# A change to a kernel

A Trainium2 kernel in raw Bass. Each change is traced through the code before it is run; then its result is given, and at the end why.

## The inputs

From the reference program:

~~~python
kernel_name = 'mk_recurrent_d1_jaxref_r4_087aae'
_drawn_inputs = setup_inputs
def setup_inputs(seed: int=0):
    np.random.seed(seed)
    _w = jnp.asarray
    def _L0_attn_setup():
        import jax, jax.numpy as jnp
        import numpy as np
        import math
        EPS_LN = 1e-05
        SCALE = 16.0
        def layer_norm(x, g):
            mean = jnp.mean(x, axis=-1, keepdims=True)
            var = jnp.var(x, axis=-1, keepdims=True)
            return (x - mean) * jax.lax.rsqrt(var + EPS_LN) * g
        def l2norm(t):
            n = jnp.linalg.norm(t, axis=-1, keepdims=True)
            return t / jnp.maximum(n, 1e-12)
        key = jax.random.key(seed)
        ks = jax.random.split(key, 4)
        b, n, dim, h, dh = (4, 512, 256, 8, 64)
        inner = h * dh
        x = jax.random.normal(ks[0], (b, n, dim), dtype=jnp.float32)
        Wq = jax.random.normal(ks[1], (dim, inner), dtype=jnp.float32) * dim ** (-0.5)
        Wkv = jax.random.normal(ks[2], (dim, 2 * dh), dtype=jnp.float32) * dim ** (-0.5)
        Wout = jax.random.normal(ks[3], (inner, dim), dtype=jnp.float32) * inner ** (-0.5)
        norm_g = jnp.ones((dim,), dtype=jnp.float32)
        out_norm_g = jnp.ones((dim,), dtype=jnp.float32)
        return {'x': x, 'norm_g': norm_g, 'Wq': Wq, 'Wkv': Wkv, 'Wout': Wout, 'out_norm_g': out_norm_g}
    _L0_attn_in = _L0_attn_setup()
    def _L0_ffn_setup():
        import jax, jax.numpy as jnp
        import numpy as np
        TOP_K = 2
        CAP_FACTOR = 1.25
        def _gelu(x):
            return 0.5 * x * (1.0 + jnp.tanh(jnp.sqrt(2.0 / jnp.pi) * (x + 0.044715 * x ** 3)))
        key = jax.random.key(seed)
        ks = jax.random.split(key, 6)
        B, S, D, F, E = (4, 512, 256, 1024, 8)
        return {'hidden_states': jax.random.normal(ks[0], (B, S, D), dtype=jnp.float32), 'wr': jax.random.normal(ks[1], (E, D), dtype=jnp.float32) * 0.02, 'w1': jax.random.normal(ks[2], (E, D, F), dtype=jnp.float32) * 0.02, 'b1': jnp.zeros((E, F), dtype=jnp.float32), 'w2': jax.random.normal(ks[3], (E, F, D), dtype=jnp.float32) * 0.02, 'b2': jnp.zeros((E, D), dtype=jnp.float32)}
    _L0_ffn_in = _L0_ffn_setup()
    _d = {'L0_attn_x': _L0_attn_in['x'], 'L0_attn_norm_g': _L0_attn_in['norm_g'], 'L0_attn_Wq': _L0_attn_in['Wq'], 'L0_attn_Wkv': _L0_attn_in['Wkv'], 'L0_attn_Wout': _L0_attn_in['Wout'], 'L0_attn_out_norm_g': _L0_attn_in['out_norm_g'], 'L0_ffn_wr': _L0_ffn_in['wr'], 'L0_ffn_w1': _L0_ffn_in['w1'], 'L0_ffn_b1': _L0_ffn_in['b1'], 'L0_ffn_w2': _L0_ffn_in['w2'], 'L0_ffn_b2': _L0_ffn_in['b2']}
    _x0 = _d['L0_attn_x']
    _d['L0_attn_x'] = jax.random.normal(jax.random.fold_in(jax.random.key(seed), 1), (4, 2048, 256), dtype=_x0.dtype)
    del _x0
    return _d
def setup_inputs(seed=0):
    import zlib
    import numpy as np
    out = dict(_drawn_inputs(seed))
    spreads = {'L0_attn_norm_g': (1.0, 0.583),
     'L0_attn_out_norm_g': (1.0, 0.6),
     'L0_ffn_b1': (0.0, 0.573),
     'L0_ffn_b2': (0.0, 0.1)}
    factors = {}
    for name, (base, spread) in spreads.items():
        noise = np.random.default_rng([zlib.crc32(name.encode()), seed]).standard_normal(out[name].shape)
        drawn = base * np.exp(spread * noise) if base else spread * noise
        out[name] = jnp.asarray(drawn.astype(out[name].dtype))
    for name, factor in factors.items():
        out[name] = (out[name] * factor).astype(out[name].dtype)
    return out
~~~

## The kernel

This version passes the check below. Parts that the changes do not touch are left out, as marked.

~~~python
from contextlib import ExitStack
import numpy as np
import concourse.bass as bass
from concourse import mybir
F32 = mybir.dt.float32
F16 = mybir.dt.float16
BF16 = mybir.dt.bfloat16
I32 = mybir.dt.int32
ALU = mybir.AluOpType
ACT = mybir.ActivationFunctionType
AX = mybir.AxisListType.X
P = 128
GT = 4
# ... lines 14 to 21 left out
class Queue:
    def __init__(self, engine):
        self.engine, self.passed = engine, {}
    def wait_ge(self, sem, value):
        if value > self.passed.get(id(sem), 0):
            self.engine.wait_ge(sem, value)
            self.passed[id(sem)] = value
# ... lines 29 to 31 left out
    def at(self, slot):
        while self.now < slot:
            yield
# ... lines 35 to 39 left out
class Ring:
    def __init__(self, banks):
        self.banks = [(b, None) for b in banks]
    def take(self, sem, value):
        bank, free = self.banks.pop(0)
        self.banks.append((bank, (sem, value)))
        return bank, free
def build_program(nc, x, norm_g, Wq, Wkv, Wout, out_norm_g, wr, w1, b1, w2, b2, out):
    B, S, D = x.shape
    INNER = Wq.shape[1]
    DH = Wkv.shape[1] // 2
    H = INNER // DH
    E, _, F = w1.shape
    T = B * S
    NT = T // P
    GP = GT * P
    NG = NT // GT
    BG = S // GP
    KB = S // P
    DC = D // P
# ... lines 60 to 71 left out
    CUT = (XG + 1) * STEPS + BEHIND
# ... lines 73 to 93 left out
    xn_turned, k_turned, q_turned, o_turned_rows = [
# ... lines 95 to 113 left out
    weighed_in = [[] for _ in slots]
    for at, (kind, a, b) in enumerate(slots):
        if kind == "att":
            place["scores", a] = at
            if b is not None:
                place["weigh", b] = at - b % 2
                weighed_in[at - b % 2].append(b)
        else:
            place[kind, a, b] = at
    def first_step(g):
        return STEPS * g + (BEHIND if g > XG else 0)
    def steps_to(g):
        return first_step(g) + STEPS + BEHIND
# ... lines 127 to 135 stand in the diff
    BY_PE = (XG, NG - 1)
    O_SPLIT, O_TURN, O_PROJECT = [], [], []
    for t in range(NT):
        g, j = divmod(t, GT)
        if g in BY_PE:
            at = experts_at + 4 * j if g == XG else place["post", 0, 0] + 1 + 6 * j
            O_SPLIT.append(at + 1)
# ... lines 143 to 153 stand in the diff
    SCATTER_AT = R_AT + 44
    W_AT = [R_AT + 46, R_AT + 62] + [place["hidden", NQ * (e - 1), 0] + 14 for e in range(2, E)]
    def by_pe(t_id):
        return GT * sum(g < t_id // GT for g in BY_PE) + (t_id % GT if t_id // GT in BY_PE else 0)
    def halves(n):
        late = n >= CUT
        for i in range(2):
            at = n - BEHIND * i - (CUT if late else 0)
            if 0 <= at < (NG - XG - 1 if late else XG + 1) * STEPS:
                g, rest = divmod(at, STEPS)
                yield i, g + (XG + 1 if late else 0), 2 * (rest // KB) + i, rest % KB
    def columns(n):
        active = [i for i, _, _, _ in halves(n)]
        return slice(active[0] * BANK, (active[-1] + 1) * BANK)
    def last_step(hh):
        g, h = divmod(hh, H)
        return first_step(g) + h // 2 * KB + KB - 1 + BEHIND * (h % 2)
    with ExitStack() as ctx:
        def sb(name, shape, dt):
            return ctx.enter_context(nc.sbuf_tensor(name, shape, dt))
        def sem(name):
            return ctx.enter_context(nc.semaphore(name))
# ... lines 176 to 183 left out
        banks = [ctx.enter_context(nc.psum_tensor(f"bank{i}", [P, BANK], F32)) for i in range(4)]
# ... lines 185 to 188 left out
        ident16 = sb("ident16", [P, P], F16)
# ... lines 190 to 212 left out
        s_hl = [sb(f"s_hl{i}", [P, GT, 2, D], F16) for i in range(2)]
# ... lines 214 to 216 left out
        xT_out = sb("xT_out", [P, 2 * DC, GP], F16)
# ... lines 218 to 222 left out
        khl = sb("khl", [P, GT, 2, 2, DH], F16)
# ... lines 224 to 226 left out
        qhl = sb("qhl", [P, H // 2, 2, 2, DH], F16)
        q_his, q_los = qhl[:, :, 0, :, :], qhl[:, :, 1, :, :]
        xT = sb("xT", [P, 2 * DC, S], F16)
        kT = [sb(f"kT{i}", [P, 2, S], F16) for i in range(2)]
        vhl_row = [sb(f"vhl{i}", [P, KB * VW], BF16) for i in range(2)]
        vhl = [v[:, :].rearrange("p (k w) -> p k w", k=KB) for v in vhl_row]
        qT = [sb(f"qT{i}", [P, H, GP], F16) for i in range(2)]
# ... lines 234 to 264 left out
        def xT_of(g):
            return xT[:, :, g * GP:(g + 1) * GP] if g < BG else xT_out[:, :, :]
# ... lines 267 to 275 left out
        m1, m2, best_key, dd, den, _, pk, kk = [vecs[:, i * NT:(i + 1) * NT] for i in range(8)]
        trash = [trash_v[:, k * NT:(k + 1) * NT] for k in range(TOP_K)]
        mask16 = work(w2_hl[1], 4)[3].bitcast(BF16).rearrange("p t e -> p (t e)")[:, 0:NT * E]
        small_loaded, g_loaded, out_g_loaded = sem("small_loaded"), sem("g_loaded"), sem("out_g_loaded")
        pool_const, dve_const = sem("pool_const"), sem("dve_const")
        small_turned, small_copied = sem("small_turned"), sem("small_copied")
        raw_loaded = [sem(f"raw_loaded{i}") for i in range(2)]
        wr_split, wr_left, zero_made = sem("wr_split"), sem("wr_left"), sem("zero_made")
        weights_hi, weights_lo = sem("weights_hi"), sem("weights_lo")
# ... lines 285 to 294 stand in the diff
        q_projected, q_copied, q_squared, q_sum, q_var, q_rstd, q_scaled, q_hi, q_lo, q_stored, qT_loaded = [
            sem(n) for n in ("q_projected", "q_copied", "q_squared", "q_sum", "q_var", "q_rstd", "q_scaled",
                             "q_hi", "q_lo", "q_stored", "qT_loaded")]
        scored, exped, lowed, half_weighed, weighed = [sem(n) for n in (
            "scored", "exped", "lowed", "half_weighed", "weighed")]
        head_inv, divided = sem("head_inv"), sem("divided")
        o_hi, o_lo, o_turned, oT_copied, oT_loaded, o_projected, o_stat, o_aggr, o_var, o_rstd = [
            sem(n) for n in ("o_hi", "o_lo", "o_turned", "oT_copied", "oT_loaded", "o_projected", "o_stat", "o_aggr",
                             "o_var", "o_rstd")]
        o_stored = [sem(f"o_stored{i}") for i in range(2)]
        s_ready = sem("s_ready")
        s_moved = [sem(f"s_moved{i}") for i in range(3)]
        routed, route_iota, route_exp, route_counted = [sem(n) for n in (
            "routed", "route_iota", "route_exp", "route_counted")]
        rows_zeroed = sem("rows_zeroed")
        rows_loaded, rows_scattered = [[sem(f"{n}{i}") for i in range(4)] for n in ("rows_loaded", "rows_scattered")]
        b2_loaded = [sem(f"b2_loaded{i}") for i in range(2)]
        xgT_loaded = [sem(f"xgT_loaded{i}") for i in range(2)]
        hidden, gelued, h_cast, h_rest = [sem(n) for n in ("hidden", "gelued", "h_cast", "h_rest")]
        expert_out, y_done = sem("expert_out"), sem("y_done")
        y_stored = [sem(f"y_stored{i}") for i in range(2)]
        c_loaded = [sem(f"c_loaded{i}") for i in range(2)]
        y_gathered = [sem(f"y_gathered{i}") for i in range(2)]
        x_again_loaded = [sem(f"x_again_loaded{i}") for i in range(2)]
        out_stored = [sem(f"out_stored{i}") for i in range(2)]
        f_first, f_both, c_tanh, c_silu, c_times, c_added = [sem(n) for n in (
# ... lines 321 to 352 left out
        where = {}
        N_ROUTE = {"prefer": 1, "base_row": 2, "trash0": 3, "trash1": 4, "gap": 16, "mask": 18, "total": 22,
# ... lines 355 to 357 left out
        def _(engine):
            pe, clock = Queue(engine), Clock()
            side = Ring(lent + side_banks)
            def small_transposes():
                bank, _ = side.take(small_copied, 2)
                where["small"] = bank
                pe.wait_ge(small_loaded, 32)
                pe.wait_ge(pool_const, 2)
                for c in range(DC):
                    nc.tensor.transpose(bank[:, c * E:(c + 1) * E], wr_sb[:, c * P:(c + 1) * P], ident32[0:E, 0:E])
                nc.tensor.transpose(bank[:, 64:64 + E * FC], b1_sb[:, :],
                                    ident32[0:E * FC, 0:E * FC]).then_inc(small_turned, 1)
# ... lines 370 to 381 stand in the diff
                        for c in range(DC):
                            at = j * 3 * E
                            t = nc.tensor.matmul(bank[:, at:at + parts * E], X[:, kind * DC + c, j * P:(j + 1) * P],
                                                 wr_parts[:, c, 0:parts, :].rearrange("p k e -> p (k e)"),
                                                 start=(j == 0 and kind == 0 and c == 0),
                                                 stop=(kind == 1 and c == DC - 1), skip_group_check=True)
                t.then_inc(s_scored, 1)
            def route():
                for k, (kind, weights) in enumerate((("total", onesb), ("counted", upto))):
                    yield from clock.at(R_AT + 20 + 3 * k)
                    bank, free = side.take(routed, N_ROUTE[kind])
                    where["route", k] = bank
                    if free:
                        pe.wait_ge(*free)
                    pe.wait_ge(dve_const, 4)
                    pe.wait_ge(routed, N_ROUTE["mask"])
                    nc.tensor.matmul(bank[:, :], weights[:, :], mask16, start=True, stop=True
# ... lines 399 to 405 stand in the diff
                gi = g % BG
                yield from clock.at(KV_AT[g])
                bank, free = side.take(kv_copied, GT * (g + 1))
                where["kv", g] = bank
                if free:
                    pe.wait_ge(*free)
                await_xT(g)
                pe.wait_ge(weights_lo, parts_to[0])
                for j in range(GT):
                    at = gi * GP + j * P
                    n = 0
                    for kind, w in ((0, wkv_hi), (0, wkv_lo), (1, wkv_hi)):
                        for c in range(DC):
                            t = nc.tensor.matmul(bank[:, j * W:(j + 1) * W], xT[:, kind * DC + c, at:at + P],
                                                 w[:, c, :], start=(j == 0 and n == 0), stop=(n == 3 * DC - 1),
# ... lines 421 to 426 stand in the diff
                yield from clock.at(Q_AT[t_id])
                bank, free = side.take(q_squared, t_id + 1)
                where["q", t_id] = bank
                if free:
                    pe.wait_ge(*free)
                await_xT(g)
                pe.wait_ge(weights_lo, parts_to[1])
                n = 0
                for kind, w in ((0, wq_hi), (0, wq_lo), (1, wq_hi)):
                    for c in range(DC):
                        t = nc.tensor.matmul(bank, xT[:, kind * DC + c, at:at + P], w[:, c, :],
# ... lines 438 to 443 stand in the diff
                if g in BY_PE:
                    turned = oT
                    yield from clock.at(O_TURN[t_id])
                    bank, free = side.take(oT_copied, by_pe(t_id) + 1)
                    where["oT", t_id] = bank
                    if free:
                        pe.wait_ge(*free)
                    pe.wait_ge(o_lo, t_id + 1)
                    pe.wait_ge(dve_const, 4)
                    view = bank.bitcast(BF16)
                    for k in range(2):
                        for c in range(IC):
                            cols = slice(c * P, (c + 1) * P)
                            part = o_rest[:, cols] if k else att_top[g % 2][:, j, cols, 1]
                            t = nc.tensor.transpose(view[:, (k * IC + c) * P:(k * IC + c + 1) * P], part,
                                                    identb[:, :])
                    t.then_inc(o_turned, 1)
                yield from clock.at(O_PROJECT[t_id])
                bank, free = side.take(s_ready, t_id + 1)
                where["o", t_id] = bank
                if free:
                    pe.wait_ge(*free)
# ... lines 466 to 471 left out
                for kind, at in ((0, 0), (0, D), (IC, 0)):
                    for c in range(IC):
                        t = nc.tensor.matmul(bank[:, 0:D], turned[:, kind + c, :], wo_hl[:, c, at:at + D],
                                             start=(n == 0), stop=(n == 3 * IC - 1))
# ... lines 476 to 484 stand in the diff
                for k_part, q_part in ((0, 0), (0, 1), (1, 0)):
                    for i, g, h, kb in halves(n):
                        into, keys = pairs[n % 2][:, i * BANK:(i + 1) * BANK], slice(kb * P, (kb + 1) * P)
                        rows = slice(i * DH, (i + 1) * DH)
                        t = nc.tensor.matmul(into, kT[g // BG % 2][rows, k_part, keys],
                                             qT[g % 2][rows, h // 2 * 2 + q_part, :],
                                             start=(k_part + q_part == 0), stop=(k_part == 1))
                t.then_inc(scored, 1)
            def weigh(n, turn):
# ... lines 494 to 501 left out
                for i, g, h, kb in halves(n):
                    b, hh = g // BG, g * H + h
                    V, bank = vhl[b % 2], acc_banks[hh % 3]
                    pe.wait_ge(v_split, BG * b + kb // GT + 1)
# ... lines 506 to 528 left out
            def first_layer(fg, f):
# ... lines 530 to 533 left out
                pe.wait_ge(xgT_loaded[fg % 2], 16 * 2 * DC * (fg // 2 + 1))
# ... lines 535 to 543 left out
            def second_layer(fg, j):
# ... lines 545 to 547 left out
                pe.wait_ge(divided, (XG + 1) * H)
# ... lines 549 to 556 left out
            def main(kind, a, b):
                if kind == "att":
                    if a == 0:
                        for bank, free in side.banks:
                            if free and any(bank is lent_bank for lent_bank in lent):
                                pe.wait_ge(*free)
# ... lines 563 to 579 left out
        def _(engine):
            act, clock = Queue(engine), Clock()
            def cast(o, i):
                return nc.scalar.activation(o, i, ACT.Copy)
            def small_copies():
                bank = where["small"]
                act.wait_ge(small_turned, 1)
                cast(wrT[:, :, :], bank[:, 0:DC * E].rearrange("p (c n) -> p c n", c=DC)).then_inc(small_copied, 1)
                cast(b1T[:, :], bank[:, 64:64 + E * FC]).then_inc(small_copied, 1)
                yield
            def weights(p):
# ... lines 591 to 596 left out
                for (a, b), hi, _, scale in piece_parts(p):
                    if scale is None:
                        cast(hi, shaped(raw[p % 2][:, a:b], hi)).then_inc(weights_hi, 1)
# ... lines 600 to 602 left out
            def statistics(g):
                i = g % 2
                xs = x_of(g)
                yield from clock.at(S_AT[g] + S_NORM[g])
                act.wait_ge(s_shift, g + 1)
                for j in range(GT):
                    if j == 2 and g >= BG:
                        yield
                    nc.scalar.activation(xs[:, j, :], xs[:, j, :], ACT.Identity, scale=rstd[:, g, 0, j:j + 1],
# ... lines 612 to 619 stand in the diff
                nc.scalar.activation(pk, dd, ACT.Exp).then_inc(route_exp, 1)
            def prepare_kv(g):
                yield from clock.at(KV_AT[g])
                act.wait_ge(kv_projected, g + 1)
                act.wait_ge(k_scaled, g)
                act.wait_ge(v_split, g)
                act.wait_ge(s_rstd, g + 1)
# ... lines 627 to 632 stand in the diff
                bank = where["q", t_id]
                act.wait_ge(q_projected, t_id + 1)
                act.wait_ge(q_scaled, t_id)
                act.wait_ge(s_rstd, g + 1)
                nc.scalar.activation(q_f[:, :, :].rearrange("p h n -> p (h n)"), bank, ACT.Copy,
                                     scale=rstd[:, g, 1, j:j + 1]).then_inc(q_copied, 1)
                act.wait_ge(q_lo, t_id)
                nc.scalar.activation(q_n[:, :, :].rearrange("p h n -> p (h n)"), bank, ACT.Square,
# ... lines 641 to 648 stand in the diff
                    yield from clock.at(O_TURN[t_id])
                    act.wait_ge(o_turned, by_pe(t_id) + 1)
                    act.wait_ge(o_projected, t_id)
                    for i in range(2):
                        act.wait_ge(o_stored[i], 16 * ((t_id - by_pe(t_id)) // 2))
                    cast(oT, where["oT", t_id].bitcast(BF16).rearrange(
                        "p (k c) -> p k c", k=2 * IC)).then_inc(oT_copied, 1)
                else:
                    u = t_id - by_pe(t_id)
                    yield from clock.at(O_SPLIT[t_id])
                    act.wait_ge(divided, H * (g + 1))
                    act.wait_ge(o_stored[u % 2], 16 * (u // 2))
                    act.wait_ge(o_projected, GT * (XG + 1) if g > XG else 0)
                    cast(o_hl[u % 2][:, 0, :], att_top[g % 2][:, j, :, 1]).then_inc(o_hi, 1)
# ... lines 663 to 674 left out
            def exponent(n):
                act.wait_ge(scored, n + 1)
# ... lines 677 to 682 left out
            def gelu(fg, f):
# ... lines 684 to 692 left out
                cast(h_hi[fg % 2][:, f, :], h_f32[k % 2]).then_inc(h_cast, 1)
# ... lines 694 to 704 left out
        def _(engine):
            dve, clock = Queue(engine), Clock()
            def constants():
                nc.vector.memset(minus_half[:, :], -0.5).then_inc(dve_const, 1)
                nc.vector.memset(h_f32[0], 0.0).then_inc(zero_made, 1)
                nc.vector.memset(onesb[:, :], 1.0).then_inc(dve_const, 1)
                dve.wait_ge(pool_const, 2)
                nc.vector.tensor_copy(ident16[:, :], ident32[:, :]).then_inc(dve_const, 1)
                nc.vector.tensor_copy(identb[:, :], ident32[:, :]).then_inc(dve_const, 1)
# ... lines 714 to 733 left out
            def statistics(g):
# ... lines 735 to 738 left out
                else:
                    dve.wait_ge(s_loaded, 16 * (g - BG + 1))
# ... lines 741 to 760 left out
                dve.wait_ge(s_normed, GT * g)
# ... lines 762 to 764 left out
                dve.wait_ge(s_hi, g + 1)
                nc.vector.tensor_tensor(s_hl[g % 2][:, :, 1, :], xs[:, :, :], s_hl[g % 2][:, :, 0, :],
                                        ALU.subtract).then_inc(s_lo, 1)
# ... lines 768 to 886 left out
            def prepare_kv(g):
                b, gi = divmod(g, BG)
# ... lines 889 to 892 left out
                dve.wait_ge(k_lo, g)
                nc.vector.tensor_tensor(k_n[:, :, :], k_f, k_f, ALU.mult).then_inc(k_sq, 1)
                if b >= 2:
                    dve.wait_ge(weighed, steps_to(BG * (b - 1) - 1))
# ... lines 897 to 906 left out
                                        ALU.mult, ALU.max).then_inc(k_var, 1)
                yield from clock.at(KV_AT[g] + 5)
                dve.wait_ge(k_rstd, g + 1)
                nc.vector.tensor_tensor(k_n[:, :, :], k_f, k_small[:, 2, :].unsqueeze(2).to_broadcast([P, GT, DH]),
# ... lines 911 to 917 stand in the diff
                                        ALU.subtract).then_inc(k_lo, 1)
            def prepare_q(t_id):
                yield from clock.at(Q_AT[t_id] + 1)
                dve.wait_ge(q_squared, t_id + 1)
                nc.vector.tensor_reduce(q_small[:, 0, :], q_n[:, :, :], AX, ALU.add).then_inc(q_sum, 1)
                dve.wait_ge(q_sum, t_id + 1)
                nc.vector.tensor_scalar(q_small[:, 1, :], q_small[:, 0, :], SCALE ** 2 / (SCALE ** 3),
                                        MIN_NORM ** 2 / SCALE ** 3, ALU.mult, ALU.max).then_inc(q_var, 1)
                yield from clock.at(Q_AT[t_id] + (5 if t_id < GT else 4))
                dve.wait_ge(q_rstd, t_id + 1)
                nc.vector.tensor_tensor(q_n[:, :, :], q_f[:, :, :],
                                        q_small[:, 2, :].unsqueeze(2).to_broadcast([P, H, DH]),
                                        ALU.mult).then_inc(q_scaled, 1)
                yield from clock.at(Q_AT[t_id] + (7 if t_id < GT else 8))
                dve.wait_ge(q_hi, t_id + 1)
                nc.vector.tensor_tensor(q_los, q_n[:, :, :].rearrange("p (a b) n -> p a b n", b=2), q_his,
                                        ALU.subtract).then_inc(q_lo, 1)
            def project_out(t_id):
# ... lines 936 to 938 left out
                dve.wait_ge(divided, H * (g + 1))
# ... lines 940 to 992 left out
            def divide(hh):
# ... lines 994 to 1000 left out
                if h == 0:
                    dve.wait_ge(o_projected, GT * (g - 1))
                    dve.wait_ge(s_hi, BG)
# ... lines 1004 to 1043 left out
        def _(engine):
            pool, clock = Queue(engine), Clock()
            def constants():
                nc.gpsimd.memset(ident32[:, :], 0.0).then_inc(pool_const, 1)
                pool.wait_ge(pool_const, 1)
                nc.gpsimd.affine_select(out=ident32[:, :], in_=ident32[:, :], compare_op=ALU.not_equal, fill=1.0,
                                        base=0, pattern=[[-1, P]], channel_multiplier=1).then_inc(pool_const, 1)
# ... lines 1051 to 1057 left out
            def statistics(g):
                yield from clock.at(S_AT[g] + (3 if g >= BG else 0))
                pool.wait_ge(dve_const, 1)
# ... lines 1061 to 1063 left out
            def route():
                yield from clock.at(R_AT)
                nc.gpsimd.iota(iota_i, [[0, NT], [-1, E]], base=E, channel_multiplier=0).then_inc(route_iota, 1)
                pool.wait_ge(routed, N_ROUTE["prefer"])
                nc.gpsimd.iota(iota_i, [[0, NT], [CAP, E]], base=0, channel_multiplier=0).then_inc(route_iota, 1)
                ii = iota_i.rearrange("p t e -> p (t e)")[:, 0:NT]
                yield
                for k in range(TOP_K):
                    pool.wait_ge(routed, N_ROUTE["trash0"] if k else N_ROUTE["base_row"])
                    nc.gpsimd.iota(ii, [[P, NT]], base=ROWS + k * T, channel_multiplier=1).then_inc(route_iota, 1)
# ... lines 1074 to 1088 left out
            def prepare_q(t_id):
                yield from clock.at(Q_AT[t_id] + 2)
                pool.wait_ge(q_var, t_id + 1)
                power(q_small[:, 2, :], q_small[:, 1, :], H).then_inc(q_rstd, 1)
# ... lines 1093 to 1114 left out
        def _(engine):
            sp, clock = Queue(engine), Clock()
# ... lines 1117 to 1124 left out
            def weights(p):
                yield from clock.at(PIECE_AT[p] - 3)
                if p >= 2:
                    sp.wait_ge(weights_lo, parts_to[p - 2])
# ... lines 1129 to 1131 left out
            def bias(e):
                yield from clock.at(max(W_AT[e], place["weigh", CUT - 1] + 1))
                sp.wait_ge(weighed, CUT)
                sp.wait_ge(y_done, GT * NQ * (e - 1))
                nc.sync.dma_start(b2_rows[e % 2], b2[e].partition_broadcast(P)).then_inc(b2_loaded[e % 2], 16)
            def statistics(g):
                if 0 < g < BG:
                    yield from clock.at((0, 0, 1, 2)[g])
                    nc.sync.dma_start(early_x[g], x_groups[g]).then_inc(early_loaded[g], 16)
                elif g >= BG:
                    yield from clock.at(S_AT[g] - 4)
                    if g > BG:
                        sp.wait_ge(s_lo, g)
                    nc.sync.dma_start(x_of(g)[:, :, :], x_groups[g]).then_inc(s_loaded, 16)
                yield from clock.at(S_AT[g] + S_STORE[g])
                sp.wait_ge(s_lo, g + 1)
# ... lines 1148 to 1176 stand in the diff
                    nc.sync.dma_start(kT[b % 2][:, k, gi * GP:(gi + 1) * GP], k_turned[g, :, k * P:(k + 1) * P],
# ... lines 1178 to 1190 stand in the diff
                        nc.sync.dma_start(qT[g % 2][:, k, :], q_turned[g, :, k * P:(k + 1) * P],
                                          transpose=True).then_inc(qT_loaded, 16)
            def zero_rows(i):
                yield from clock.at(base[0] + 3 * i)
                sp.wait_ge(zero_made, 1)
                nc.sync.dma_start(zeroed_rows[i], h_f32[0].bitcast(F16)).then_inc(rows_zeroed, 16)
            def move_rows(t):
                i = t % 4
                yield from clock.at(SCATTER_AT + 2 * t - 6)
                for k in range(2):
                    sp.wait_ge(s_stored[k], 16 * NG // 2)
                sp.wait_ge(s_scored, NG)
                sp.wait_ge(rows_scattered[i], 16 * TOP_K * (t // 4))
                nc.sync.dma_start(moving[i], xn_tiles[t]).then_inc(rows_loaded[i], 16)
            def load_routed(fg):
                yield from clock.at(max(SCATTER_AT + 2 * NT, O_PROJECT[XG * GT - 1]) + 8 if fg < 2 else
                                    place["hidden", fg - 2, FC - 1])
                for i in range(4):
                    sp.wait_ge(rows_scattered[i], 16 * TOP_K * NT // 4)
                sp.wait_ge(o_projected, XG * GT)
                sp.wait_ge(hidden, FC * (fg - 1))
# ... lines 1212 to 1214 left out
            def project_out(t_id):
                g, j = divmod(t_id, GT)
                if g not in BY_PE:
                    u = t_id - by_pe(t_id)
                    yield from clock.at(O_SPLIT[t_id] + 2)
                    sp.wait_ge(o_hi, u + 1)
                    sp.wait_ge(o_lo, t_id + 1)
                    nc.sync.dma_start(o_tiles[t_id], o_hl[u % 2][:, :, :].rearrange("p k n -> p (k n)")
                                      ).then_inc(o_stored[u % 2], 16)
                    if j == GT - 1:
                        yield from clock.at(O_TURN[t_id])
                        for i in range(2):
                            sp.wait_ge(o_stored[i], 16 * (u + 1) // 2)
# ... lines 1228 to 1231 left out
                if t_id < EARLY:
                    sp.wait_ge(s_ready, t_id + 1)
                    nc.sync.dma_start(attn_tiles[t_id], s_rows[t_id % 3][:, :]).then_inc(s_moved[t_id % 3], 16)
            def store_rows(fg):
                yield from clock.at(place["second", fg, GT - 1] + 1)
                sp.wait_ge(y_done, GT * (fg + 1))
                nc.sync.dma_start(expert_groups[fg], yout[fg % 2]
                                  ).then_inc(y_stored[fg % 2], 16)
            def combine(t_id):
                i = C_SEQ[t_id]
                yield from clock.at(C_AT[t_id])
                sp.wait_ge(expert_out, FG * GT)
                if t_id < EARLY:
                    sp.wait_ge(s_moved[t_id % 3], 16 * (t_id // 3 + 1))
                    if t_id >= 2:
                        sp.wait_ge(c_times, C_SEQ[t_id - 2] + 1)
                    nc.sync.dma_start(c_rows[t_id % 2], attn_tiles[t_id]).then_inc(c_loaded[t_id % 2], 16)
                sp.wait_ge(c_added, i - 1)
                nc.sync.dma_start(x_again[i % 2], x_tiles[t_id]).then_inc(x_again_loaded[i % 2], 16)
                yield from clock.at(C_AT[t_id] + 16)
                sp.wait_ge(c_added, i + 1)
# ... lines 1253 to 1260 left out
            for i in range(2):
                sp.wait_ge(out_stored[i], 16 * NT // 2)
_INS = ["L0_attn_x", "L0_attn_norm_g", "L0_attn_Wq", "L0_attn_Wkv", "L0_attn_Wout", "L0_attn_out_norm_g",
        "L0_ffn_wr", "L0_ffn_w1", "L0_ffn_b1", "L0_ffn_w2", "L0_ffn_b2"]
def kernel(**inputs):
# ... lines 1266 to 1269 left out
    for name in _INS:
        a = np.ascontiguousarray(inputs[name])
        arrays[f"in_{name}"] = a
        args.append(nc.dram_tensor(f"in_{name}", a.shape, mybir.dt.from_np(a.dtype), kind="ExternalInput").ap())
    shape = arrays["in_L0_attn_x"].shape
    args.append(nc.dram_tensor("out_0", shape, F32, kind="ExternalOutput").ap())
# ... lines 1276 to 1278 left out
~~~

## The check

Each version is built for the chip and then run in the instruction-level simulator with its race detector on. The run must end, and the outputs must be finite and agree with the reference within bounds. A version can fail by a data race, a semaphore race, a deadlock, NaN or inf, wrong values, a read of memory that it has not written, or a refusal by the build. The simulator fills memory that was never written with NaN and refuses most reads of bytes that still belong to an earlier tile.

## Change 1, to the kernel above

~~~diff
--- before.py
+++ after.py
@@ -127,9 +127,10 @@
     base = [place["scores", first_step(g)] for g in range(NG)]
     S_AT = [3 * g for g in range(BG)] + [base[0] + 24 * (g - BG) - 1 for g in range(BG, NG)]
     S_SHIFT, S_NORM, S_HI, S_LO, S_STORE, S_TURN, S_LOGITS = [
-        [early] * BG + [late] * (NG - BG) for early, late in ((3, 5), (4, 7), (5, 9), (6, 11), (7, 12), (9, 15), (12, 26))]
+        [early] * BG + [late] * (NG - BG) for early, late in ((3, 5), (4, 7), (5, 9), (6, 11), (9, 12), (9, 15), (12, 26))]
     KV_AT = [12 + 6 * g for g in range(BG)]
     KV_AT += [base[g - BG] + 38 for g in range(BG, NG)]
+    EARLY_K_TURN, EARLY_Q_TURN = 9, 11
     Q_AT = [12 + 6 * j for j in range(GT)]
     for t in range(GT, NT):
         Q_AT.append(max(base[0] + 1, base[t // GT - 1] + 16 * (t % GT) - 2))
@@ -143,11 +144,11 @@
             O_TURN.append(at + 4)
             O_PROJECT.append(at + 7)
         else:
-            O_SPLIT.append(base[g + 1] + 12 + 4 * j)
-            O_TURN.append(base[g + 1] + 30)
-            O_PROJECT.append(base[g + 1] + 35 + 8 * j)
+            O_SPLIT.append(base[g + 1] + 11 + 3 * j)
+            O_TURN.append(base[g + 1] + 24)
+            O_PROJECT.append(base[g + 1] + 36 + 8 * j)
     C_AT = [base[XG + 1] + 20 + 13 * t if t < EARLY else O_SPLIT[t] + 8 if t // GT in BY_PE else
-            base[t // GT + 1] + 33 + 12 * (t % GT) for t in range(NT)]
+            base[t // GT + 1] + 34 + 12 * (t % GT) for t in range(NT)]
     C_ORDER = sorted(range(NT), key=lambda t: C_AT[t])
     C_SEQ = {t: i for i, t in enumerate(C_ORDER)}
     R_AT = S_AT[-1] + S_LOGITS[-1] + 2
@@ -285,10 +286,12 @@
         s_loaded, s_stat, s_aggr, s_var, s_inv, s_var2, s_rstd, s_shift = [sem(n) for n in (
             "s_loaded", "s_stat", "s_aggr", "s_var", "s_inv", "s_var2", "s_rstd", "s_shift")]
         early_loaded = [sem(f"early_loaded{g}") for g in range(BG)]
-        s_normed, s_hi, s_lo, x_turned, s_scored, s_logits = [sem(n) for n in (
-            "s_normed", "s_hi", "s_lo", "x_turned", "s_scored", "s_logits")]
+        s_normed, s_hi, s_lo, s_turned, s_turned_copied, x_turned, s_scored, s_logits = [sem(n) for n in (
+            "s_normed", "s_hi", "s_lo", "s_turned", "s_turned_copied", "x_turned", "s_scored", "s_logits")]
         s_stored = [sem(f"s_stored{i}") for i in range(2)]
         xT_loaded, kv_projected, kv_copied = [sem(n) for n in ("xT_loaded", "kv_projected", "kv_copied")]
+        k_turned_early, kT_copied, q_turned_early, qT_copied = [
+            sem(n) for n in ("k_turned_early", "kT_copied", "q_turned_early", "qT_copied")]
         v_hi, v_split, k_sq, k_sum, k_var, k_rstd, k_scaled, k_hi, k_lo, k_stored, kT_loaded = [
             sem(n) for n in ("v_hi", "v_split", "k_sq", "k_sum", "k_var", "k_rstd", "k_scaled", "k_hi", "k_lo",
                              "k_stored", "kT_loaded")]
@@ -370,12 +373,33 @@
                 yield
             def statistics(g):
                 X = xT_of(g)
+                for half in range(2 if g < BG else 0):
+                    yield from clock.at(S_AT[g] + S_TURN[g] + half)
+                    bank, free = side.take(s_turned_copied, 2 * g + half + 1)
+                    where["xT", g, half] = bank
+                    if free:
+                        pe.wait_ge(*free)
+                    pe.wait_ge(s_lo, g + 1)
+                    pe.wait_ge(dve_const, 4)
+                    view = bank.bitcast(F16)
+                    n = 0
+                    for k in range(2):
+                        for c in range(DC):
+                            for j in range(2):
+                                t = nc.tensor.transpose(view[:, n * P:(n + 1) * P],
+                                                        s_hl[g % 2][:, 2 * half + j, k, c * P:(c + 1) * P],
+                                                        ident16[:, :])
+                                n += 1
+                    t.then_inc(s_turned, 1)
                 yield from clock.at(S_AT[g] + S_LOGITS[g])
                 bank, free = side.take(s_logits, g + 1)
                 where["logits", g] = bank
                 if free:
                     pe.wait_ge(*free)
-                pe.wait_ge(x_turned, 16 * 2 * DC * (g + 1))
+                if g < BG:
+                    pe.wait_ge(s_turned_copied, 2 * (g + 1))
+                else:
+                    pe.wait_ge(x_turned, 16 * 2 * DC * (g - BG + 1))
                 pe.wait_ge(wr_split, 3)
                 for j in range(GT):
                     for kind, parts in ((0, 3), (1, 2)):
@@ -399,7 +423,7 @@
                                      ).then_inc(route_counted, 1)
             def await_xT(g):
                 if g < BG:
-                    pe.wait_ge(x_turned, 16 * 2 * DC * (g + 1))
+                    pe.wait_ge(s_turned_copied, 2 * (g + 1))
                 else:
                     pe.wait_ge(xT_loaded, 16 * 2 * DC * (g - BG + 1))
             def prepare_kv(g):
@@ -421,6 +445,19 @@
                                                  skip_group_check=True)
                             n += 1
                 t.then_inc(kv_projected, 1)
+                if g < BG:
+                    yield from clock.at(KV_AT[g] + EARLY_K_TURN)
+                    bank, free = side.take(kT_copied, g + 1)
+                    where["kT", g] = bank
+                    if free:
+                        pe.wait_ge(*free)
+                    pe.wait_ge(k_lo, g + 1)
+                    view = bank.bitcast(F16)
+                    for k in range(2):
+                        for j in range(GT):
+                            t = nc.tensor.transpose(view[:, (k * GT + j) * P:(k * GT + j + 1) * P],
+                                                    khl[:, j, k, :, :].rearrange("p a b -> p (a b)"), ident16[:, :])
+                    t.then_inc(k_turned_early, 1)
             def prepare_q(t_id):
                 g, j = divmod(t_id, GT)
                 at = (g % BG) * GP + j * P
@@ -438,6 +475,19 @@
                                              start=(n == 0), stop=(n == 3 * DC - 1))
                         n += 1
                 t.then_inc(q_projected, 1)
+                if t_id < GT:
+                    yield from clock.at(Q_AT[t_id] + EARLY_Q_TURN)
+                    bank, free = side.take(qT_copied, t_id + 1)
+                    where["qT", t_id] = bank
+                    if free:
+                        pe.wait_ge(*free)
+                    pe.wait_ge(q_lo, t_id + 1)
+                    view = bank.bitcast(F16)
+                    for h in range(H):
+                        t = nc.tensor.transpose(view[:, h * P:(h + 1) * P],
+                                                qhl[:, h // 2, h % 2, :, :].rearrange("p a b -> p (a b)"),
+                                                ident16[:, :])
+                    t.then_inc(q_turned_early, 1)
             def project_out(t_id):
                 g, j = divmod(t_id, GT)
                 turned = oT_group[g % 2][:, :, j * P:(j + 1) * P]
@@ -476,9 +526,15 @@
                         n += 1
                 t.then_inc(o_projected, 1)
             def scores(n):
-                for _, g, _, kb in halves(n):
-                    pe.wait_ge(qT_loaded, 16 * H * (g + 1))
-                    pe.wait_ge(kT_loaded, 16 * 2 * (BG * (g // BG) + kb // GT + 1))
+                for _, g, h, kb in halves(n):
+                    if g == 0:
+                        pe.wait_ge(qT_copied, GT)
+                    else:
+                        pe.wait_ge(qT_loaded, 16 * (H * (g - 1) + 2 * (h // 2 + 1)))
+                    if g < BG:
+                        pe.wait_ge(kT_copied, kb // GT + 1)
+                    else:
+                        pe.wait_ge(kT_loaded, 16 * 2 * (BG * (g // BG - 1) + kb // GT + 1))
                 if n == CUT:
                     pe.wait_ge(gelued, FG * FC)
                 pe.wait_ge(exped, n - 1)
@@ -612,8 +668,15 @@
                                          bias=shift[:, j:j + 1]).then_inc(s_normed, 1)
                 yield from clock.at(S_AT[g] + S_HI[g])
                 act.wait_ge(s_normed, GT * (g + 1))
+                act.wait_ge(s_turned, 2 * min(g - 1, BG))
                 act.wait_ge(s_stored[i], 16 * (g // 2))
                 cast(s_hl[i][:, :, 0, :], x_of(g)[:, :, :]).then_inc(s_hi, 1)
+                for half in range(2 if g < BG else 0):
+                    yield from clock.at(S_AT[g] + S_TURN[g] + half)
+                    act.wait_ge(s_turned, 2 * g + half + 1)
+                    cast(xT_of(g)[:, :, half * 2 * P:(half + 1) * 2 * P],
+                         where["xT", g, half].bitcast(F16).rearrange("p (k c) -> p k c", k=2 * DC)
+                         ).then_inc(s_turned_copied, 1)
             def route():
                 yield from clock.at(R_AT + 13)
                 act.wait_ge(routed, N_ROUTE["gap"])
@@ -627,6 +690,11 @@
                 for j in range(GT):
                     nc.scalar.activation(kv_f[:, j, :], where["kv", g][:, j * W:(j + 1) * W], ACT.Copy,
                                          scale=rstd[:, g, 1, j:j + 1]).then_inc(kv_copied, 1)
+                if g < BG:
+                    yield from clock.at(KV_AT[g] + EARLY_K_TURN)
+                    act.wait_ge(k_turned_early, g + 1)
+                    cast(kT[0][:, :, g * GP:(g + 1) * GP], where["kT", g].bitcast(F16).rearrange(
+                        "p (k c) -> p k c", k=2)).then_inc(kT_copied, 1)
             def prepare_q(t_id):
                 g, j = divmod(t_id, GT)
                 yield from clock.at(Q_AT[t_id])
@@ -641,8 +709,14 @@
                                      scale=rstd[:, g, 1, j:j + 1]).then_inc(q_squared, 1)
                 yield from clock.at(Q_AT[t_id] + 6)
                 act.wait_ge(q_scaled, t_id + 1)
-                act.wait_ge(q_stored, 16 * t_id)
+                act.wait_ge(q_turned_early, min(t_id, GT))
+                act.wait_ge(q_stored, 16 * (t_id - GT) if t_id > GT else 0)
                 cast(q_his, q_n[:, :, :].rearrange("p (a b) n -> p a b n", b=2)).then_inc(q_hi, 1)
+                if t_id < GT:
+                    yield from clock.at(Q_AT[t_id] + EARLY_Q_TURN)
+                    act.wait_ge(q_turned_early, t_id + 1)
+                    cast(qT[0][:, :, j * P:(j + 1) * P], where["qT", t_id].bitcast(F16).rearrange(
+                        "p (h c) -> p h c", h=H)).then_inc(qT_copied, 1)
             def project_out(t_id):
                 g, j = divmod(t_id, GT)
                 if g in BY_PE:
@@ -911,7 +985,8 @@
                                         ALU.mult).then_inc(k_scaled, 1)
                 twice = k_n[:, :, :].unsqueeze(2).to_broadcast([P, GT, 2, DH])
                 dve.wait_ge(k_scaled, g + 1)
-                dve.wait_ge(k_stored, 16 * g)
+                dve.wait_ge(k_turned_early, min(g, BG))
+                dve.wait_ge(k_stored, 16 * (g - BG) if g > BG else 0)
                 nc.vector.tensor_copy(khl[:, :, 0, :, :], twice).then_inc(k_hi, 1)
                 dve.wait_ge(k_hi, g + 1)
                 nc.vector.tensor_tensor(khl[:, :, 1, :, :], twice, khl[:, :, 0, :, :],
@@ -1148,29 +1223,32 @@
                 nc.sync.dma_start(xn_groups[g], s_hl[g % 2][:, :, :, :].rearrange("p j k d -> p j (k d)")
                                   ).then_inc(s_stored[g % 2], 16)
                 yield from clock.at(S_AT[g] + S_TURN[g])
+                if g < BG:
+                    return
                 sp.wait_ge(s_stored[g % 2], 16 * (g // 2 + 1))
                 if g > BG:
                     sp.wait_ge(s_scored, g)
                 for k in range(2 * DC):
-                    nc.sync.dma_start(xT_of(g)[:, k, :], xn_turned[g, :, k * P:(k + 1) * P],
+                    nc.sync.dma_start(xT_out[:, k, :], xn_turned[g, :, k * P:(k + 1) * P],
                                       transpose=True).then_inc(x_turned, 16)
             def prepare_kv(g):
                 b, gi = divmod(g, BG)
-                if g >= BG:
-                    yield from clock.at(KV_AT[g] - 14)
-                    sp.wait_ge(s_stored[g % 2], 16 * (g // 2 + 1))
-                    sp.wait_ge(q_projected, GT * (g - BG + 1))
-                    sp.wait_ge(kv_projected, g)
-                    sp.wait_ge(s_scored, BG)
-                    for k in range(2 * DC):
-                        nc.sync.dma_start(xT[:, k, gi * GP:(gi + 1) * GP], xn_turned[g, :, k * P:(k + 1) * P],
-                                          transpose=True).then_inc(xT_loaded, 16)
+                if g < BG:
+                    return
+                yield from clock.at(KV_AT[g] - 22)
+                sp.wait_ge(s_stored[g % 2], 16 * (g // 2 + 1))
+                sp.wait_ge(q_projected, GT * (g - BG + 1))
+                sp.wait_ge(kv_projected, g)
+                sp.wait_ge(s_scored, BG)
+                for k in range(2 * DC):
+                    nc.sync.dma_start(xT[:, k, gi * GP:(gi + 1) * GP], xn_turned[g, :, k * P:(k + 1) * P],
+                                      transpose=True).then_inc(xT_loaded, 16)
                 yield from clock.at(KV_AT[g] + 7)
                 sp.wait_ge(k_lo, g + 1)
                 nc.sync.dma_start(k_groups[g], khl[:, :, :, :, :].rearrange("p j k a b -> p j (k a b)")
                                   ).then_inc(k_stored, 16)
                 yield from clock.at(KV_AT[g] + 10)
-                sp.wait_ge(k_stored, 16 * (g + 1))
+                sp.wait_ge(k_stored, 16 * (g - BG + 1))
                 if b >= 2:
                     sp.wait_ge(scored, steps_to(BG * (b - 1) - 1))
                 for k in range(2):
@@ -1178,13 +1256,15 @@
                                       transpose=True).then_inc(kT_loaded, 16)
             def prepare_q(t_id):
                 g, j = divmod(t_id, GT)
+                if g == 0:
+                    return
                 yield from clock.at(Q_AT[t_id] + 9)
                 sp.wait_ge(q_lo, t_id + 1)
                 nc.sync.dma_start(q_tiles[t_id], qhl[:, :, :, :, :].rearrange("p a k b n -> p (a k b n)")
                                   ).then_inc(q_stored, 16)
                 if j == GT - 1:
                     yield from clock.at(Q_AT[t_id] + 12)
-                    sp.wait_ge(q_stored, 16 * GT * (g + 1))
+                    sp.wait_ge(q_stored, 16 * GT * g)
                     if g >= 2:
                         sp.wait_ge(scored, steps_to(g - 2))
                     for k in range(H):
~~~

### Trace

1. The hunks, in order.
 - Schedule: early `S_STORE` goes 7→9. `EARLY_K_TURN=9` and `EARLY_Q_TURN=11` are new. `O_SPLIT`, `O_TURN`, `O_PROJECT` and `C_AT` shift.
 - Semaphores: `s_turned`, `s_turned_copied`, `k_turned_early`, `kT_copied`, `q_turned_early` and `qT_copied` are added.
 - PE: transposes of `s_hl` and `khl` for the first batch, and of `qhl` for its first group, into side banks. `await_xT` and the logits wait change. `scores` gets new waits, with a partial count on `qT_loaded`.
 - ACT: copies of those banks into `xT`, `kT[0]` and `qT[0]`, plus new reuse waits.
 - DVE: the reuse wait on `khl` changes.
 - SP: early transposing DMAs go, counts are rebased, and the `xT` load moves from `KV_AT[g]-14` to `-22`.

2. Shapes. S=2048, so GP=512, BG=4, NG=16, NT=64, DC=2, H=8. A bank bitcast to F16 holds 1024 elements.
 - xT: n runs 0..7 over k, c, j. Block n=(k*2+c)*2+j lands at column (k*2+c)*256+j*128. The copy splits 1024 into 4×256 and writes `xT[..., half*256:(half+1)*256]`, so the order matches. For g=3, half=1, columns 1792..2047 are written, the end of S.
 - kT: (k*4+j)*128 is read as 2×512 into `kT[0][:, :, g*512:...]`. Each source is [P,128], two copies of 64, which fills rows 0..127 as the old DMA did.
 - qT: h picks `qhl[:, h//2, h%2]`, the column block order of the store `(a k b n)`. Scores read `h//2*2+q_part`, which agrees.

3. Legality. Source, identity and output are all F16. The runs are 128 long and even, the form in which the Trainium skill's PSUM page says that a 2-byte transpose places every element correctly. Each set fills one bank by itself, so cleared bits hurt no open group. ScalarE may read PSUM in any dtype. `dve_const` reaches 4 only after `ident16` and `identb`, and PE waits for 4 before its first F16 transpose.

4. Are the sources complete? `s_lo` follows a wait on `s_hi`, `k_lo` follows `k_hi`, and `q_lo` follows `q_hi`. PE waits for g+1 or t_id+1 of each, so both halves are ordered before the transpose.

5. Can `s_hl` be overwritten early? ACT waits `s_turned >= 2*min(g-1,4)`: g=2 gives 2, g=3 gives 4, g=4 gives 6, g=5 gives 8. Each is the count for all transposes of g-2. The store is covered by `s_stored[i] >= 16*(g//2)`. DVE's low half follows `s_hi`. In slots, g=2 needs the PE work of slots 9 and 10 at slot 11, and the store at slot 9. No cycle forms.

6. `khl` and `qhl` reuse. For `khl`, g=1 waits for one early turn. g=4 waits for four. g=5 also waits for `k_stored` 16, the first DMA store, and g=15 for 176, which is 11 stores. The PE turn at `KV_AT[g-1]+9` is `KV_AT[g]+3`, ahead of DVE's +5. For `qhl`, t=3 waits for 3 and t=4 for 4. t=5 also waits for 16 and t=63 for 944, or 59 stores. The PE turn at `Q_AT[t]+5` precedes ACT's +6.

7. Side banks. Each take records the copy's semaphore: `s_turned_copied` 2g+half+1, `kT_copied` g+1, `qT_copied` t+1. Each copy increments exactly once per take, so the last values are 8, 4 and 4. A later user waits for the reader to finish. The ring's length is left out; no cycle shows in the printed releases.

8. Could scores(0) wait for ever on `qT_copied` 4? The last early q turn is placed at slot 30+11=41 on PE and ACT. That deadlocks if `base[0]` lies before it. The lines that set the place are left out. The old SP load for the same group stood at slot 42, which agrees with a later base. Nothing printed puts it earlier.

9. Rebased counts. SP waits `k_stored` 16*(g-3): g=4 gives 16. It waits `q_stored` 16*4*g: g=1 gives 64, from tiles 4..7. `x_turned` for g=4 needs 64, from its four transposes. `kT_loaded` for g=4 needs 32*(kb//4+1), from batch 1's own loads. The counts agree.

10. Overwrites by later DMAs. `xT` columns of group 0 are rewritten for g=4 after `q_projected` 4, `kv_projected` 4 and `s_scored` 4, which cover all readers and, through them, the ACT writers. The load now stands at `base[0]+16`. The store of g=4 stands at `base[0]-1+12`, which is +11, so SP has issued it. For g=5 the slots are `base[1]+16` against a store at `base[0]+35`. `kT[0]` for b=2 waits for `scored` through g=3, and `qT[0]` for g=2 through g=0.

11. The partial wait. `qT_loaded >= 16*(8*(g-1)+2*(h//2+1))`: g=1, h=0 needs 32 of 128, h=7 needs 128, and g=2, h=0 needs 160. If the loads complete in issue order, blocks 0..2*(h//2)+1 are exactly those read. The Trainium skill's DMA page warns that completion is not FIFO per issuing engine and that shared counts may be met by a later DMA. Is this a semaphore race?

12. A comparison tests how the check treats it. Before the change, PE waited for `kT_loaded >= 32` at scores(0), while SP could have issued groups 1..3 on the same semaphore with no wait on `kT_loaded`. `k_lo` of those groups depends on no such load, and their projections stand on PE before scores(0). `x_turned >= 64` likewise stood beside group 1's four transposes, issued without a wait on group 0's. A detector that let those transposes on SP meet the wait in any order would have refused the starting kernel. The new partial count has the same form: one queue, issue order, a prefix. The hardware risk remains, but the printed passing waits count against a report here.

13. Moved output slots. For groups outside `BY_PE`, the splits stand at +11, 14, 17, 20 and the stores at +13, 16, 19, 22. Split j=2 reuses the buffer of j=0, stored at +13 before +17. The turn at +24 follows the last store at +22. Projections run +36..+60 and, for `t >= EARLY`, combine ends at +50..+86, after each. Whether the last `divide` stands before +11 is decided by left-out lines; the slot moved by one only.

14. Weighing. Data mapping, reuse and counts all close. The riskiest new access is the PE read of `qT[g % 2]` after the partial `qT_loaded` wait. It closes only on in-order completion of SP's transposes, which the former `kT_loaded` and `x_turned` waits also required. If it fails, the forecast would be a semaphore race, with a slot-order deadlock next. The forecast is a pass with real doubt.

Verdict before the run: it passes the check (chance of passing: 69 in 100).

### Result

The version failed with a semaphore race.

~~~text
SemaphoreRace: PE (I-3853) waits for semaphore $164 qT_loaded >= 32, which can be met by SP (I-82056) (incremented it to 16), SP (I-82057) (incremented it to 32) and also by SP (I-82061) (incremented it to 96), SP (I-82062) (incremented it to 112): on hardware the wait may pass after either.
~~~

## Trying a fix

Step 11 raised this point and step 12 argued it away. In SP's `prepare_q`, the H=8 transposes of a group all add 16 to `qT_loaded`, with no wait between them. For g=1 and h=0 the new partial wait in `scores` asks for 16*(8*0+2*1)=32. The message lets I-82056 and I-82057 reach 32, but equally I-82061 and I-82062, whose issue-order values are 96 and 112. PE could then read blocks that have not landed. Step 12's `kT_loaded` and `x_turned` waits each counted whole groups, with a later store and its wait between groups, likely what ordered them. A repair must count the group's whole burst, 128 for g=1. The wait is the faulty line; the other printed transpose waits already count whole groups.

~~~diff
--- before.py
+++ after.py
@@ -531,5 +531,5 @@
                         pe.wait_ge(qT_copied, GT)
                     else:
-                        pe.wait_ge(qT_loaded, 16 * (H * (g - 1) + 2 * (h // 2 + 1)))
+                        pe.wait_ge(qT_loaded, 16 * H * g)
                     if g < BG:
                         pe.wait_ge(kT_copied, kb // GT + 1)
~~~

All 8 increments of group g are needed for 128*g, so no subset can satisfy it. The next group's transposes need tiles whose projections stand on PE after this wait, so their increments follow it. The starting kernel waited for the same whole groups, and the loads of group 1 stand near `base[0]+58`, before `base[1]` if a group spans 64 slots. The main risk is a second fault among the moved slots or early turns, hidden until now. Chance of passing: 82 in 100.

The patched version passed the check.

The check accepts `16 * H * g` and reports no second fault; the patched version was not run on a chip. By the printed slots, the last three of the next group's four tiles are projected after the wait, which is enough, since the next burst needs all four; the lines that run the slots are left out. The patch cures the fault. It gives up the change's partial wait, so head pair 0 again waits for all eight blocks of its group. The try's "must" is too strong: a separate semaphore for each head pair, at `.then_inc(qT_loaded, 16)` in SP's `prepare_q`, is another possible repair.

## Why change 1 failed

On a shared DMA semaphore, an increment that a wait did not count is harmless only if it is ordered after that wait or after the increments it counted; otherwise it may stand in for one of them. That is the race detector's rule, and it agrees with the Trainium skill's DMA page. Before the change, `scores` asked for the group's full burst. On a chip, PE could read unlanded `qT` data (not run).

The trace in hindsight. Step 11 computed the 32 of 128 and asked the right question. Step 12 dismissed it wrongly: "The new partial count has the same form: one queue, issue order, a prefix." It took `kT_loaded >= 32` and `x_turned >= 64` in the passing kernel to be equally exposed. Between the groups counted there, SP stands at `sp.wait_ge(k_stored, 16 * (g + 1))` or `sp.wait_ge(s_stored[g % 2], 16 * (g // 2 + 1))`, for a store issued after the earlier group's transposes.

The DMA page says that a DMA's increment lands only after every earlier write from that SDMA engine. The full count of such a store on 16 engines therefore likely orders the earlier transposes before the next group's. Nothing similar stands inside `for k in range(H)`.

Step 14 repeats the error by saying that the former waits also required in-order completion. The page cited in step 11 already denied that order, so the evidence was on hand. The slot-order deadlock it ranked second did not appear; the patched version keeps those slots.

To carry over. When a wait on a shared DMA semaphore is lowered from a batch's full count to a prefix, check whether other DMAs of the batch can supply that count. Before citing an older wait as equal, look for what orders the increments it did not count after the wait, or after the increments it counted; a completion wait between batches is one such thing.
